# A change to a kernel

A Trainium2 kernel in raw Bass. Each change is traced through the code before it is run; then its result is given, and at the end why.

## The inputs

From the reference program:

~~~python
kernel_name = 'mk_xattn_ffn_d2_seqx_r4_5add20'
~~~

The reference program's inputs, by name, type and shape:

~~~text
x: float32 [4, 512, 256]
ctx_1024: float32 [4, 512, 256]
L0_xattn_W_diff: float32 [256, 256]
L0_xattn_b_diff: float32 [256]
L0_xattn_ln_g: float32 [256]
L0_xattn_ln_b: float32 [256]
L0_xattn_W1: float32 [1024, 256]
L0_xattn_b1: float32 [1024]
L0_xattn_W2: float32 [256, 1024]
L0_xattn_b2: float32 [256]
L0_ffn_W_in: float32 [256, 256]
L0_ffn_b_in: float32 [256]
L0_ffn_W_gate: float32 [256, 8]
L0_ffn_b_gate: float32 [8]
L0_ffn_W1: float32 [8, 256, 1024]
L0_ffn_b1: float32 [8, 1024]
L0_ffn_W2: float32 [8, 1024, 256]
L0_ffn_b2: float32 [8, 256]
L0_ffn_W_out: float32 [256, 256]
L0_ffn_b_out: float32 [256]
L1_xattn_Wq: float32 [256, 256]
L1_xattn_bq: float32 [256]
L1_xattn_Wk: float32 [256, 256]
L1_xattn_bk: float32 [256]
L1_xattn_Wv: float32 [256, 256]
L1_xattn_bv: float32 [256]
L1_xattn_Wo: float32 [256, 256]
L1_xattn_bo: float32 [256]
L1_ffn_w_red: float32 [256, 16]
L1_ffn_wg: float32 [8, 16]
L1_ffn_W1: float32 [8, 256, 512]
L1_ffn_b1: float32 [8, 512]
L1_ffn_W2: float32 [8, 512, 256]
L1_ffn_b2: float32 [8, 256]
~~~

## The kernel

This version passes the check below. Parts that the changes do not touch are left out, as marked.

~~~python
import numpy as np
import concourse.bass as bass
from concourse import mybir
from contextlib import ExitStack
from itertools import islice
F32 = mybir.dt.float32
F32R = mybir.dt.float32r
F16 = mybir.dt.float16
I32 = mybir.dt.int32
U32 = mybir.dt.uint32
ALU = mybir.AluOpType
ACT = mybir.ActivationFunctionType
AX = mybir.AxisListType
NB, TB, P, D = 4, 4, 128, 256
NT = NB * TB
S = 512
E = 8
TOK = 256
SUB = TOK // P
N0 = (2 * NT * P + E * (TOK - 1)) // TOK
N1 = (NT * P + E * (TOK - 1)) // TOK
H0, H1 = 1024, 512
NH, HD = 16, 16
WS = 64.0
VS = 64.0
LNES = float(np.log(1024.0))
class Queue:
    def __init__(self, sem):
        self.sem, self.n, self.items = sem, 0, []
    def __call__(self, fn, *waits, inc=True):
        self.items.append((fn, flat(waits), inc))
        if inc:
            self.n += 1
            return (self.sem, self.n)
        return None
    def last(self):
        return (self.sem, self.n)
    def play(self, eng):
        seen = {}
        for fn, waits, inc in self.items:
            for sem, value in waits:
                if value > seen.get(sem.name, 0):
                    eng.wait_ge(sem, value)
                    seen[sem.name] = value
            made = fn(eng)
            if inc:
                made.then_inc(self.sem, 1)
def flat(waits):
    out = []
    for w in waits:
        if w is None:
            continue
        if isinstance(w, list):
            out += flat(w)
        else:
            out.append(w)
    return out
class Buf:
    def __init__(self, ap, rel=None):
        self.ap, self.rel = ap[(slice(None),) * len(ap.shape)], rel or []
class Ring:
    def __init__(self, aps):
        self.bufs, self.at = [Buf(a) for a in aps], 0
    def take(self):
        b = self.bufs[self.at % len(self.bufs)]
        self.at += 1
        return b
def build(nc, a, out, stop=4):
    ctx = ExitStack()
    with ctx:
        base = [nc.sbuf_base + (-nc.sbuf_base) % 64]
        names = [0]
        def at(off, shape, dt=F32):
            names[0] += 1
            return nc.alloc_sbuf_tensor_at(f"t{names[0]}", shape, dt, offset=off)
        def size(shape, dt):
            n = 2 if dt == F16 else 4
            for s in shape[1:]:
                n *= s
            return n + (-n) % 32
        class Zone:
            def __init__(self, start, length):
                self.start, self.end, self.at = start, start + length, start
            def __call__(self, *shape, dt=F32):
                t = at(self.at, list(shape), dt)
                self.at += size(shape, dt)
                assert self.at <= self.end, (shape, self.at - self.end)
                return t
            def reset(self):
                self.at = self.start
        class Zones:
            def __init__(self, *zones):
                self.zones = zones
            def __call__(self, *shape, dt=F32):
                n = size(shape, dt)
                for z in self.zones:
                    if z.at + n <= z.end:
                        return z(*shape, dt=dt)
                raise AssertionError(("no room", shape, [z.end - z.at for z in self.zones]))
        def sem(name):
            return ctx.enter_context(nc.semaphore(name))
        K = 1024
        b0 = base[0]
        PZ = Zone(b0, 40 * K)
        WA = Zone(PZ.end, 20 * K)
        SZ = Zone(WA.end, 19 * K)
        MZ = Zone(SZ.end, 128 * K)
        assert MZ.end <= nc.sbuf_usable_end, (MZ.end, nc.sbuf_usable_end)
        T = Queue(sem("s_pe"))
        V = Queue(sem("s_dve"))
        A = Queue(sem("s_act"))
        G = Queue(sem("s_pool"))
        Y = Queue(None)
        chans = {}
        def dma(q, name, o, i, *waits):
            if name not in chans:
                chans[name] = [sem("d_" + name), 0]
            c = chans[name]
            c[1] += 16
            s, v = c[0], c[1]
            q(lambda e: e.dma_start(o, i).then_inc(s, 16), *waits, inc=False)
            return (s, v)
        def everyone():
            return [T.last(), V.last(), A.last(), G.last()] + [(c[0], c[1]) for c in chans.values()]
        PB = [ctx.enter_context(nc.psum_tensor(f"pb{i}", [128, 1024], F32)) for i in range(4)]
        def banks(ids):
            return Ring([PB[i // 2][:, i % 2 * 512:i % 2 * 512 + 512] for i in ids])
        def pairs(ids):
            return Ring([PB[i][:, :] for i in ids])
        def held(rings, toks):
            for r in rings:
                for b in r.bufs:
                    b.rel = toks
        X = PZ(128, NT, D)
        ident = PZ(128, 128)
        identh = PZ(128, 128, dt=F16)
        bc_off = PZ.at
        bc = PZ(128, 7, D)
        bgate = PZ(128, E)
        Win_off = PZ.at
        Win = PZ(128, 2, D)
        bin_off = PZ.at
        bin_ = PZ(128, D)
        Wg = PZ(128, 2, E)
        Wout_off = PZ.at
        Wout = PZ(128, 2, D)
        Wqkv = PZ(128, 4, 2, D)
        wred = PZ(128, 2, 16)
        wg8 = PZ(8, 16)
        pp = PZ(128, 16)
        b1m = PZ(128, 64)
        U = PZ(128, 128)
        ones = PZ(128, 128)
        io8 = PZ(128, E)
        ioj = PZ(128, 32)
        W1T = WA(128, 2, H0)
        W2T = WA(128, 8, D)
        WdT = WA(128, 2, D)
        lng, lnb, bdiff, b2a, bout, bo, bv = (bc[:, i, :] for i in range(7))
        ld = {}
        ld["ident"] = dma(Y, "ident", ident[:, :], a["ident"])
        xv = a["x"].rearrange("b (t p) d -> b p t d", p=128)
        cv = a["ctx_1024"].rearrange("b (t p) d -> b p t d", p=128)
        tx = {}
        def load_x(b):
            tx[b] = dma(Y, f"x{b}", X[:, 4 * b:4 * b + 4, :], xv[b])
        def bcast(n):
            return a[n].partition_broadcast(128)
        def loads_p():
            dma(Y, "wp", pp[:, :], a["pp"])
            for i, n in enumerate(["L0_xattn_ln_g", "L0_xattn_ln_b", "L0_xattn_b_diff", "L0_xattn_b2", "L0_ffn_b_out",
                                   "L1_xattn_bo", "L1_xattn_bv"]):
                t = dma(Y, "wp", bc[:, i, :], bcast(n))
            return t
        def loads_a():
            dma(Y, "wa", WdT[:, :, :], a["WdT"])
            dma(Y, "wa", W1T[:, :, :], a["W1T"])
            return dma(Y, "wa", W2T[:, :, :], a["W2T"])
        def loads_b():
            dma(Y, "wb", Win[:, :, :], a["Win"])
            dma(Y, "wb", bin_[:, :], bcast("L0_ffn_b_in"))
            dma(Y, "wb", Wg[:, :, :], a["Wg"])
            dma(Y, "wb", bgate[:, :], bcast("L0_ffn_b_gate"))
            dma(Y, "wb", U[:, :], a["U"])
            dma(Y, "wb", io8[:, :], a["io8"])
            dma(Y, "wb", ioj[:, :], a["ioj"])
            dma(Y, "wb", Wout[:, :, :], a["Wout"])
            return dma(Y, "wb", b1m[:, :], a["b1m0"])
        t_oneset = V(lambda e: e.memset(ones[:, :], 1.0))
        t_idh = V(lambda e: e.tensor_copy(identh[:, :], ident[:, :]), ld["ident"])
        def vts(o, i, s1, s2, o0, o1, *w):
            return V(lambda e: e.tensor_scalar(o, i, s1, s2, o0, o1), *w)
        def vtt(o, x, y, op, *w, q=None):
            return (q or V)(lambda e: e.tensor_tensor(o, x, y, op), *w)
        def vstt(o, x, s, y, o0, o1, *w):
            return V(lambda e: e.scalar_tensor_tensor(out=o, in0=x, scalar=s, in1=y, op0=o0, op1=o1), *w)
        def vcopy(o, i, *w):
            return V(lambda e: e.tensor_copy(o, i), *w)
        def act(o, i, f, *w, bias=0.0, scale=1.0, accum=None):
            if accum is None:
                return A(lambda e: e.activation(o, i, f, bias=bias, scale=scale), *w)
            return A(lambda e: e.activation(o, i, f, bias=bias, scale=scale, accum_out=accum), *w)
        def acopy(o, i, *w):
            return act(o, i, ACT.Copy, *w)
        def mm(o, l, r, st, sp, *w, inc=False, skip=False):
            return T(lambda e: e.matmul(o, l, r, start=st, stop=sp, skip_group_check=skip), *w, inc=inc)
        def tr(o, i, idn, *w, inc=False):
            return T(lambda e: e.transpose(o, i, idn), *w, inc=inc)
        smalls = []
        def rsqrt(v, n, tmp, *w, parts=128):
            y, i1, t1, hv = (tmp[0:parts, k * n:(k + 1) * n] for k in range(4))
            c = V(lambda e: e.tensor_single_scalar(i1.bitcast(I32), v.bitcast(I32), 1, ALU.logical_shift_right), *w)
            vts(hv, v, -0.5, None, ALU.mult, ALU.bypass)
            c = V(lambda e: e.tensor_scalar(y.bitcast(I32), i1.bitcast(I32), -1.0, float(0x5f3759df), ALU.mult, ALU.add), c)
            for _ in range(3):
                c = vtt(t1, y, hv, ALU.mult, c)
                c = vtt(t1, t1, y, ALU.mult, c)
                c = vstt(y, t1, 1.5, y, ALU.add, ALU.mult, c)
            return y, c
        def ln_stats(tiles, zone, *w):
            n = len(tiles)
            st, mv, ve, tmp = zone(128, n, 6), zone(128, n, 2), zone(128, n), zone(128, 4 * n)
            for i, t in enumerate(tiles):
                wi = w[0][i] if isinstance(w[0], list) and len(w[0]) == n and len(w) == 1 else list(w)
                s = V(lambda e, i=i, t=t: e.bn_stats(st[:, i, :], t), wi)
            for i in range(n):
                g = V(lambda e, i=i: e.bn_aggr(mv[:, i, :], st[:, i, :]), s)
            c = vts(ve[:, :], mv[:, :, 1], 1e-5, None, ALU.add, ALU.bypass, g)
            y, c = rsqrt(ve[:, :], n, tmp[:, :], c)
            return [(mv[:, i, 0:1], y[:, i:i + 1]) for i in range(n)], c
        def weave(*gens):
            gens = [g for g in gens if g is not None]
            while gens:
                for g in list(gens):
                    if next(g, gens) is gens:
                        gens.remove(g)
        def beside(main, *sides, drain=True):
            due = [0.0] * len(sides)
            for _ in main:
                for i, (side, rate) in enumerate(sides):
                    due[i] += rate
                    while due[i] >= 1:
                        due[i] -= 1
                        next(side, None)
            for side, _ in sides:
                weave(side if drain else None)
        def pause(n):
            for _ in range(n):
                yield
        def chain(*gens):
            for g in gens:
                yield from g
        def keep(g, box):
            box += (yield from g)
        load_x(0)
        t_wc = dma(Y, "wc", Wqkv[:, 1:3, :, :], a["Wqkv"][:, 1:3])
        PS = Zone(PZ.at, PZ.end - PZ.at)
        ww, d01, pi_keep = PS(128, 3, NT), PS(128, NT), PS(128, 2, NT)
        tei_keep = [PS(1, N0) for _ in range(3)]
        LNZ = Zones(Zone(SZ.start + 16 * K, 3 * K), PS)
        CT = [Buf(MZ(128, 4, D + 1)) for _ in range(2)]
        TQ, TC, LQ, LC = (Buf(MZ(128, 4, D)) for _ in range(4))
        DT = [Buf(MZ(128, 2, S)) for _ in range(2)]
        LT = [Buf(MZ(128, 2, S)) for _ in range(2)]
        ET = [Buf(MZ(128, 4, S)) for _ in range(2)]
        UB = Ring([MZ(128, D)[:, :] for _ in range(2)])
        UT = Ring([MZ(128, 2, 128)[:, :, :] for _ in range(2)])
        XB = [Buf(MZ(128, 4, D))]
        stage = [MZ.at, MZ.at + 8 * K, MZ.at + 12 * K, MZ.at + 16 * K]
        UZ = [Buf(MZ(128, 4, D)) for _ in range(1)] * 2
        Q = [Buf(MZ(128, 4, D)) for _ in range(3)]
        HT = [Buf(MZ(128, 2, S)) for _ in range(2)]
        gt_at = MZ.at
        GT = Ring([MZ(128, S)[:, :] for _ in range(10)])
        FZ = Zone(MZ.at, MZ.end - MZ.at)
        bT, bS, bY = banks([0, 1]), banks([2, 3, 4]), banks([5, 6, 7])
        t_neg = [V(lambda e, c=c: e.memset(c.ap[:, :, D:D + 1], -1.0)) for c in CT]
        st = {}
        def transpose4(ring, tiles, evac, *w):
            k = ring.take()
            for i, t in enumerate(tiles):
                tok = tr(k.ap[:, i * 128:(i + 1) * 128], t, ident[:, :], k.rel, ld["ident"], *w, inc=i == len(tiles) - 1)
            tok = evac(k.ap, tok)
            k.rel = [tok]
            return tok
        def pre(b):
            ct, q = CT[b % 2], Q[b % 3]
            tc = dma(Y, f"c{b % 2}", ct.ap[:, :, 0:D], cv[b], ct.rel)
            sc, tk = ln_stats([X[:, 4 * b + t, :] for t in range(4)], LNZ, tx[b])
            for t in range(4):
                tq = vts(q.ap[:, t, :], X[:, 4 * b + t, :], *sc[t], ALU.subtract, ALU.mult, tk, q.rel)
            yield from pause(2)
            sums, r = LNZ(128, 8), LNZ(128, 24)
            for t in range(4):
                th = act(TC.ap[:, t, :], ct.ap[:, t, 0:D], ACT.Tanh, tc, TC.rel, accum=sums[:, 4 + t:5 + t])
            for t in range(4):
                th = act(TQ.ap[:, t, :], q.ap[:, t, :], ACT.Tanh, tq, TQ.rel, accum=sums[:, t:t + 1])
            yield from pause(3)
            c = vts(r[:, 0:8], sums[:, :], 0.499, 128.0 + 1e-8, ALU.mult, ALU.add, th)
            c = V(lambda e: e.reciprocal(r[:, 0:8], r[:, 0:8]), c)
            vts(r[:, 8:16], r[:, 0:8], 0.499, None, ALU.mult, ALU.bypass, c)
            c = vts(r[:, 16:24], r[:, 0:8], 0.5, None, ALU.mult, ALU.bypass, c)
            yield
            for src, dst, o in ((TQ, LQ, 0), (TC, LC, 4)):
                for t in range(4):
                    tl = act(dst.ap[:, t, :], src.ap[:, t, :], ACT.Ln, c, dst.rel,
                             scale=r[:, 8 + o + t:9 + o + t], bias=r[:, 16 + o + t:17 + o + t])
            yield from pause(3)
            for src, o in ((TQ, 0), (TC, 4)):
                for t in range(4):
                    tp = vts(src.ap[:, t, :], src.ap[:, t, :], r[:, 8 + o + t:9 + o + t], r[:, 16 + o + t:17 + o + t],
                             ALU.mult, ALU.add, tl)
            tr_ = vtt(LQ.ap[:, :, :], LQ.ap[:, :, :], LC.ap[:, :, :], ALU.subtract, tl, q=G)
            td = vtt(TQ.ap[:, :, :], TQ.ap[:, :, :], TC.ap[:, :, :], ALU.subtract, tp)
            TC.rel, LC.rel = [td], [tr_]
            yield from pause(3)
            for c in range(2):
                e1 = transpose4(bT, [TQ.ap[:, t, c * 128:(c + 1) * 128] for t in range(4)],
                                lambda k, tok, c=c: acopy(DT[b % 2].ap[:, c, :], k, tok, DT[b % 2].rel), td)
                yield
            TQ.rel = [T.last()]
            tqb = vtt(q.ap[:, :, :], q.ap[:, :, :], bdiff.unsqueeze(1).to_broadcast([128, 4, D]), ALU.add, t_wp, th, tq, q=G)
            txb = vtt(X[:, 4 * b:4 * b + 4, :], X[:, 4 * b:4 * b + 4, :], lnb.unsqueeze(1).to_broadcast([128, 4, D]),
                      ALU.add, t_wp, tq, q=G)
            for c in range(2):
                e2 = transpose4(bT, [LQ.ap[:, t, c * 128:(c + 1) * 128] for t in range(4)],
                                lambda k, tok, c=c: acopy(LT[b % 2].ap[:, c, :], k, tok, LT[b % 2].rel), tr_)
                yield
            LQ.rel = [T.last()]
            st[b] = dict(tc=tc, e=[e1, e2], tqb=tqb, txb=txb)
        def s_exp(b):
            s = st[b]
            for mc in range(4):
                k = bS.take()
                for c in range(2):
                    tok = mm(k.ap, LT[b % 2].ap[:, c, mc * 128:(mc + 1) * 128], DT[b % 2].ap[:, c, :], c == 0, c == 1,
                             s["e"], k.rel, inc=c == 1)
                te = act(ET[b % 2].ap[:, mc, :], k.ap, ACT.Exp, tok, ET[b % 2].rel, scale=-1.0 / 16)
                k.rel = [te]
                yield
            DT[b % 2].rel = LT[b % 2].rel = [tok]
            s["te"] = te
        def rest(b):
            s, ct, q = st[b], CT[b % 2], Q[b % 3]
            rinv = LNZ(128, 4)
            tf, us = [], []
            for t in range(4):
                k = bY.take()
                for mc in range(4):
                    tok = mm(k.ap[:, 0:D + 1], ET[b % 2].ap[:, mc, t * 128:(t + 1) * 128], ct.ap[:, mc, :], mc == 0, mc == 3,
                             s["te"], s["tc"], t_neg, k.rel, inc=mc == 3)
                u = UB.take()
                c = V(lambda e, k=k, t=t: e.reciprocal(rinv[:, t:t + 1], k.ap[:, D:D + 1]), tok)
                c = vstt(u.ap, k.ap[:, 0:D], rinv[:, t:t + 1], ct.ap[:, t, 0:D], ALU.mult, ALU.add, c, u.rel)
                k.rel = [c]
                us.append((u, c))
                if t % 2 == 1:
                    yield
                    for tt in (t - 1, t):
                        u, c = us[tt]
                        kt = bT.take()
                        for cc in range(2):
                            tok = tr(kt.ap[:, cc * 128:(cc + 1) * 128], u.ap[:, cc * 128:(cc + 1) * 128], ident[:, :], c,
                                     kt.rel, inc=cc == 1)
                        u.rel = [tok]
                        ut = UT.take()
                        ev = acopy(ut.ap, kt.ap[:, 0:256].rearrange("p (c n) -> p c n", c=2), tok, ut.rel)
                        kt.rel = [ev]
                        ky = bY.take()
                        for cc in range(2):
                            tok = mm(ky.ap[:, 0:D], ut.ap[:, cc, :], WdT[:, cc, :], cc == 0, cc == 1, ev, t_wa, ky.rel,
                                     inc=cc == 1)
                        ut.rel = [tok]
                        f = vtt(q.ap[:, tt, :], ky.ap[:, 0:D], q.ap[:, tt, :], ALU.add, tok, s["tqb"])
                        ky.rel = [f]
                        tf.append(f)
                        yield
            ET[b % 2].rel = [tok]
            ct.rel = [T.last(), V.last()]
            sc, tk = ln_stats([q.ap[:, t, :] for t in range(4)], LNZ, tf)
            z = UZ[b % 2]
            for t in range(4):
                tz = vts(z.ap[:, t, :], q.ap[:, t, :], *sc[t], ALU.subtract, ALU.mult, tk, z.rel)
            tfb = vtt(q.ap[:, :, :], q.ap[:, :, :], b2a.unsqueeze(1).to_broadcast([128, 4, D]), ALU.add, tz, q=G)
            yield
            for c in range(2):
                eh = transpose4(bT, [z.ap[:, t, c * 128:(c + 1) * 128] for t in range(4)],
                                lambda k, tok, c=c: vts(HT[b % 2].ap[:, c, :], k, pp[:, c:c + 1], pp[:, 2 + c:3 + c],
                                                        ALU.mult, ALU.add, tok, HT[b % 2].rel), tz)
            z.rel = [T.last()]
            s["eh"], s["tfb"] = eh, tfb
            yield
        def mlp(b):
            s, q = st[b], Q[b % 3]
            gts = []
            for hc in range(8):
                k, g = bS.take(), GT.take()
                for c in range(2):
                    tok = mm(k.ap, W1T[:, c, hc * 128:(hc + 1) * 128], HT[b % 2].ap[:, c, :], c == 0, c == 1, s["eh"],
                             k.rel, inc=c == 1)
                tg = act(g.ap, k.ap, ACT.Gelu, tok, g.rel, bias=pp[:, 4 + hc:5 + hc])
                k.rel = [tg]
                gts.append((g, tg))
                yield
            HT[b % 2].rel = [tok]
            to = []
            for t in range(4):
                k = bY.take()
                for hc in range(8):
                    g, tg = gts[hc]
                    tok = mm(k.ap[:, 0:D], g.ap[:, t * 128:(t + 1) * 128], W2T[:, hc, :], hc == 0, hc == 7, tg, k.rel,
                             inc=hc == 7)
                    if t == 3:
                        g.rel = [(T.sem, T.n + (hc < 7))]
                o = vtt(q.ap[:, t, :], k.ap[:, 0:D], q.ap[:, t, :], ALU.add, tok, s["tfb"])
                k.rel = [o]
                to.append(o)
                yield
            sc, tk = ln_stats([q.ap[:, t, :] for t in range(4)], LNZ, to)
            z = XB[0]
            for t in range(4):
                tz = vstt(z.ap[:, t, :], q.ap[:, t, :], sc[t][0], lng, ALU.subtract, ALU.mult, tk, z.rel)
            q.rel = [tz]
            s["x1"] = []
            for t in range(4):
                tx1 = vstt(X[:, 4 * b + t, :], z.ap[:, t, :], sc[t][1], X[:, 4 * b + t, :], ALU.mult, ALU.add, tz, s["txb"])
                s["x1"].append(tx1)
            z.rel = [tx1]
            yield
        kd = nc.dram_tensor("kd", (NB, 2, 128, 2, S), F32, kind="Internal").ap()
        qd = nc.dram_tensor("qd", (NB, 2, 128, 2, S), F32, kind="Internal").ap()
        md = nc.dram_tensor("md", (NB, NH, S), F32, kind="Internal").ap()
        vd = nc.dram_tensor("vd", (NB, 128, 4, NH, 64), F16, kind="Internal").ap()
        tkd, tvd = {}, {}
        def project(ring, hl, src, wi, bi, c, *w):
            k = ring.take()
            for kk in range(2):
                tok = mm(k.ap, Wqkv[:, wi, kk, c * 128:(c + 1) * 128], src[:, kk, :], kk == 0, kk == 1, *w, k.rel, t_wc if wi == 1 else t_wd,
                         inc=kk == 1)
            hi = hl.ap[:, 0, :]
            th = act(hi, k.ap, ACT.Identity, tok, hl.rel, t_wp, bias=pp[:, bi + c:bi + c + 1])
            tl = vstt(hl.ap[:, 1, :], k.ap, pp[:, bi + c:bi + c + 1], hi.bitcast(F32), ALU.add, ALU.subtract, th, hl.rel)
            k.rel = [tl]
            return th, tl
        ctts = {}
        def kv_load(b):
            ct = KVC.take()
            ctts[b] = ct, dma(Y, f"ctt{b % 2}", ct.ap, a["ctxT"][b], ct.rel)
        def kv(b):
            ct, tct = ctts[b]
            for c in range(2):
                hl = KHL.take()
                th, tl = project(bS, hl, ct.ap, 1, 14, c, tct)
                tw = dma(G, f"kw{c}", kd[b].rearrange("q p c n -> p q c n")[:, :, c, :], hl.ap.bitcast(F32), th, tl)
                tkd[b] = tkd.get(b, []) + [tw]
                hl.rel = [tw]
                yield
            for t in range(4):
                k, f = bY.take(), VF.take()
                for kk in range(2):
                    tok = mm(k.ap[:, 0:D], ct.ap[:, kk, t * 128:(t + 1) * 128], Wqkv[:, 2, kk, :], kk == 0, kk == 1,
                             tct, k.rel, t_wc, inc=kk == 1)
                c = vstt(f.ap, k.ap[:, 0:D], VS, bv64[:, :], ALU.mult, ALU.add, tok, t_bv, f.rel)
                k.rel = [c]
                fv = f.ap.rearrange("p (h d) -> p h d", d=16)
                th = acopy(VAB.ap[:, t, :, 0:16], fv, c, VAB.rel, t_va)
                tl = vtt(VAB.ap[:, t, :, 32:48], fv, VAB.ap[:, t, :, 0:16], ALU.subtract, th)
                f.rel = [tl]
                yield
            ct.rel = [tok]
            if b + 2 < NB:
                kv_load(b + 2)
            tvd[b] = dma(G, f"vw{b}", vd[b], VAB.ap, tl)
            VAB.rel = [tvd[b]]
        gz = Zone(gt_at, 28 * K)
        KVC = Ring([gz(128, 2, S) for _ in range(2)])
        KHL = Ring([gz(128, 2, S, dt=F32R) for _ in range(2)])
        VAB = Buf(gz(128, 4, NH, 64, dt=F16))
        VF = Ring([gz(128, D) for _ in range(2)])
        bv64 = gz(128, D)
        t_wp = loads_p()
        t_bv = vts(bv64[:, :], bv, VS, None, ALU.mult, ALU.bypass, t_wp)
        t0 = V(lambda e: e.memset(VAB.ap[:, :, :, 16:64], 0.0))
        t_va = V(lambda e: e.memset(VAB.ap[:, :, :, 16:17], VS), t0)
        def finish():
            ov = out.rearrange("b (t p) d -> p (b t) d", p=128)
            t = dma(Y, "out", ov, X[:, :, :], everyone())
            Y(lambda e: e.wait_ge(*t), inc=False)
        def emit():
            block = ctx.enter_context(nc.Block())
            @block.sync
            def _(eng):
                Y.play(eng)
            @block.gpsimd
            def _(eng):
                G.play(eng)
            @block.scalar
            def _(eng):
                A.play(eng)
            @block.vector
            def _(eng):
                V.play(eng)
            @block.tensor
            def _(eng):
                T.play(eng)
        buf0 = nc.dram_tensor("buf0", (N0 * TOK, 2 * D), F16, kind="Internal").ap()
        obuf0 = nc.dram_tensor("obuf0", (N0 * TOK, D), F32, kind="Internal").ap()
        buf1 = nc.dram_tensor("buf1", (N1 * TOK, 2 * D), F16, kind="Internal").ap()
        obuf1 = nc.dram_tensor("obuf1", (N1 * TOK, D), F32, kind="Internal").ap()
        def zero_rows(buf, n):
            return dma(Y, buf.tensor.name, buf.rearrange("(j p) d -> p j d", p=128),
                       zt[:, :].unsqueeze(1).to_broadcast([128, n * SUB, 2 * D]), t_zt, T.last())
        class Weights:
            def __init__(self, zone, e1, e2):
                self.w1h, self.w1l = zone(128, e1, dt=F16), zone(128, e1, dt=F16)
                self.w2h, self.w2l = zone(128, e2, dt=F16), zone(128, e2, dt=F16)
                self.t1, self.t2 = [], []
        CH = 1024
        QR, R0, RATE0 = 2, 1.2, 1.55
        SP, MP = (1.4, 1.4), 5
        def split_weights(src, hi, lo, n, ring, tag, *w, late=()):
            toks, ahead, r = [], [], [slice(i * CH, (i + 1) * CH) for i in range(n // CH)]
            def fetch(i):
                s = ring.take()
                ahead.append((s, dma(Y, f"{tag}{ring.at % len(ring.bufs)}", s.ap, src[:, r[i]], s.rel, *w)))
            for i in range(len(ring.bufs)):
                fetch(i)
            yield
            for i in range(len(r)):
                s, td = ahead.pop(0)
                th = act(hi[:, r[i]], s.ap, ACT.Copy, td, *w, *late, scale=WS)
                yield
                tl = vstt(lo[:, r[i]], s.ap, WS, hi[:, r[i]], ALU.mult, ALU.subtract, th, td, *w, *late)
                s.rel = [tl]
                toks = [tl]
                if i + len(ring.bufs) < len(r):
                    fetch(i + len(ring.bufs))
                yield
            return toks
        def routing(ns, idx, nt_max, zone, *w):
            O = [zone(128, NT, E) for _ in range(ns)]
            M = O[0] if ns == 1 else zone(128, NT, E)
            C = [zone(128, NT, E) for _ in range(2)]
            tot, tmp = zone(128, NT, E), zone(128, NT, E)
            sm, smi, cmp, tef = zone(128, 6, E), zone(128, E), zone(1, nt_max, E), zone(1, nt_max)
            tei = [zone(1, nt_max) for _ in range(3)]
            pf, pi = zone(128, ns, NT), zone(128, ns, NT)
            io = io8[:, :].unsqueeze(1).to_broadcast([128, NT, E])
            for s in range(ns):
                c = vtt(O[s][:, :, :], io, idx[:, s, :].unsqueeze(2).to_broadcast([128, NT, E]), ALU.is_equal, *w)
            if ns == 2:
                c = vtt(M[:, :, :], O[0][:, :, :], O[1][:, :, :], ALU.add, c)
            m2 = M[:, :, :].rearrange("p t e -> p (t e)")
            k1, k2 = bY.take(), bY.take()
            mm(k1.ap[:, 0:128], U[:, :], m2, True, True, c, k1.rel, *w)
            tp = mm(k2.ap[:, 0:128], ones[:, :], m2, True, True, k2.rel, t_oneset, inc=True)
            c = vcopy(tot[:, :, :], k2.ap[:, 0:128].rearrange("p (t e) -> p t e", e=E), tp)
            k2.rel = [c]
            cur = tot
            for i, sh in enumerate((1, 2, 4, 8)):
                nx = C[i % 2]
                vcopy(nx[:, 0:sh, :], cur[:, 0:sh, :], c)
                c = vtt(nx[:, sh:, :], cur[:, sh:, :], cur[:, 0:NT - sh, :], ALU.add, c)
                cur = nx
            V(lambda e: e.tensor_scalar(smi[:, :].bitcast(I32), cur[:, NT - 1, :], float(TOK - 1), None, ALU.add, ALU.bypass), c)
            c = V.last()
            c = V(lambda e: e.tensor_single_scalar(smi[:, :].bitcast(I32), smi[:, :].bitcast(I32), 8, ALU.logical_shift_right), c)
            c = vcopy(sm[:, 0, :], smi[:, :].bitcast(I32), c)
            p = 0
            for i, sh in enumerate((1, 2, 4)):
                vcopy(sm[:, i + 1, 0:sh], sm[:, p, 0:sh], c)
                c = vtt(sm[:, i + 1, sh:], sm[:, p, sh:], sm[:, p, 0:E - sh], ALU.add, c)
                p = i + 1
            vtt(sm[:, 4, :], sm[:, 3, :], sm[:, 0, :], ALU.subtract, c)
            ce = vtt(cmp[:, :, :], sm[0:1, 3, :].unsqueeze(1).to_broadcast([1, nt_max, E]),
                     ioj[0:1, 0:nt_max].unsqueeze(2).to_broadcast([1, nt_max, E]), ALU.is_le, c)
            ce = V(lambda e: e.tensor_reduce(tef[:, :], cmp[:, :, :], AX.X, ALU.add), ce)
            return O, M, C, cur, tot, tmp, sm, k1, ce, tef, tei, pf, pi, c
        def positions(ns, r, hc):
            O, M, C, cur, tot, tmp, sm, k1, ce, tef, tei, pf, pi, c = r
            n2 = 2 * hc * 128
# ... lines 582 to 595 left out
        def scatter(buf, rows, pi, ns, tag, *w):
            for t in range(NT):
                for s in range(ns):
                    name = tag
                    chans.setdefault(name, [sem("d_" + name) if name not in chans else chans[name][0], 0])
                    ch = chans[name]
                    ch[1] += 16
                    G(lambda e, t=t, s=s, ch=ch: e.indirect_dma_start(
                        out=buf, out_offset=bass.IndirectOffsetOnAxis(ap=pi[:, s, t:t + 1].bitcast(U32), axis=0),
                        in_=rows[:, t, :], in_offset=None).then_inc(ch[0], 16), *w, inc=False)
            return (ch[0], ch[1])
        def experts(zone, buf, obuf, n, HC, W, func, b1m, b2m, tei, tag, *w, deep=False):
# ... lines 608 to 619 left out
            regs = {}
            def reg(q, key, src, top):
                def go(e):
                    regs[key] = e.value_load(src, min_val=0, max_val=top)
                q(go, *w, inc=False)
            fetched = []
            def fetch(j):
                if j < n:
                    x = xr.take()
                    fetched.append((x, dma(Y, f"{tag}x{xr.at % 2}", x.ap, bv_[j], x.rel, *w)))
# ... lines 630 to 694 left out
            tout, mids = [], None
            fetch(0)
            fetch(1)
            nxt = load(0)
            for j in range(n):
                fetch(j + 2)
                cur = up(j, *nxt)
                if j + 1 < n:
                    nxt = load(j + 1)
                if deep and mids is not None:
                    tout = tout[-1:] + down(j - 1, mids)
                mids = cur
# ... lines 707 to 711 left out
        def gather(obuf, pi, s, t, dst, name, *w):
            chans.setdefault(name, [sem("d_" + name) if name not in chans else chans[name][0], 0])
            ch = chans[name]
            ch[1] += 16
            G(lambda e: e.indirect_dma_start(
                out=dst, out_offset=None, in_=obuf,
                in_offset=bass.IndirectOffsetOnAxis(ap=pi[:, s, t:t + 1].bitcast(U32), axis=0)).then_inc(ch[0], 16),
                *w, inc=False)
            return (ch[0], ch[1])
        W0 = Weights(Zone(MZ.start, 128 * K), E * 2 * H0, E * 2 * H0)
        HL = at(SZ.start, [128, NT, 2 * D], F16)
        rz = Zone(FZ.at, 8 * K)
        XN = HF = Buf(FZ(128, 4, D))
        XT_ = HT_ = Buf(FZ(128, 4, D))
        SR = Ring([FZ(128, CH) for _ in range(2)] + [at(o, [128, CH]) for o in stage])
        zt = FZ(128, 2 * D, dt=F16)
        t_zt = V(lambda e: e.memset(zt[:, :], 0.0))
        lgz, top, idxu = FZ(128, NT, E), FZ(128, NT, 8), FZ(128, NT, 8)
        b2m0 = at(WA.start, [128, E * D])
        SRW = Ring([at(WA.start + 8 * K + 4 * K * i, [128, CH]) for i in range(3)])
        def moe_pre(b):
            sc, tk = ln_stats([X[:, 4 * b + t, :] for t in range(4)], FZ, st[b]["x1"])
            for t in range(4):
                c = vts(XN.ap[:, t, :], X[:, 4 * b + t, :], *sc[t], ALU.subtract, ALU.mult, tk, XN.rel)
            yield from pause(MP)
            xt4 = XT_.ap[:, :, :].rearrange("p a n -> p (a n)").rearrange("p (c n) -> p c n", c=2)
            for c2 in range(2):
                ev = transpose4(bT, [XN.ap[:, t, c2 * 128:(c2 + 1) * 128] for t in range(4)],
                                lambda k, tok: acopy(xt4[:, c2, :], k, tok, XT_.rel), c)
            XN.rel = [T.last()]
            yield from pause(2)
            for t in range(4):
                k = bY.take()
                for c2 in range(2):
                    tok = mm(k.ap[:, 0:D], xt4[:, c2, t * 128:(t + 1) * 128], Win[:, c2, :], c2 == 0, c2 == 1, ev, t_wb,
                             k.rel, inc=c2 == 1)
                th = vtt(HF.ap[:, t, :], k.ap[:, 0:D], bin_[:, :], ALU.add, tok, HF.rel, t_wb)
                k.rel = [th]
                if t % 2:
                    yield
            XT_.rel = [tok]
            hs = HL[:, 4 * b:4 * b + 4, :]
            tc_ = acopy(hs[:, :, 0:D], HF.ap[:, :, :], th)
            ht4 = HT_.ap[:, :, :].rearrange("p a n -> p (a n)").rearrange("p (c n) -> p c n", c=2)
            for c2 in range(2):
                ev = transpose4(bT, [HF.ap[:, t, c2 * 128:(c2 + 1) * 128] for t in range(4)],
                                lambda k, tok: acopy(ht4[:, c2, :], k, tok, HT_.rel), th)
            tl = vtt(hs[:, :, D:2 * D], HF.ap[:, :, :], hs[:, :, 0:D], ALU.subtract, tc_, q=G)
            HF.rel = [T.last(), tl]
            yield from pause(2)
            k = bY.take()
            for t in range(4):
                for c2 in range(2):
                    tok = mm(k.ap[:, t * E:(t + 1) * E], ht4[:, c2, t * 128:(t + 1) * 128], Wg[:, c2, :], c2 == 0, c2 == 1,
                             ev, t_wb, k.rel, inc=c2 == 1)
            HT_.rel = [tok]
            lg = lgz[:, 4 * b:4 * b + 4, :]
            c = vtt(lg, k.ap[:, 0:4 * E].rearrange("p (t e) -> p t e", e=E), bgate[:, :].unsqueeze(1).to_broadcast([128, 4, E]),
                    ALU.add, tok)
            k.rel = [c]
            for t in range(4):
                tt = 4 * b + t
                cm = V(lambda e, tt=tt: e.max(top[:, tt, :], lgz[:, tt, :]), c)
            for t in range(4):
                tt = 4 * b + t
                ci = V(lambda e, tt=tt: e.max_index(idxu[:, tt, :].bitcast(U32), top[:, tt, :], lgz[:, tt, :]), cm)
            st[b]["i"], st[b]["hl"] = ci, tl
            yield
        kvs = chain(*[kv(b) for b in range(NB)])
        def head(b):
            yield from pre(b)
            yield from s_exp(b)
        h0 = head(0)
        kv_load(0)
        next(h0)
        kv_load(1)
        load_x(1)
        t_wa = loads_a()
        load_x(2)
        load_x(3)
        t_wd = dma(Y, "wd", Wqkv[:, ::3, :, :], a["Wqkv"][:, ::3])
        t_wb = loads_b()
        beside(h0, (kvs, 1.0), drain=False)
        for b in range(NB):
            weave(head(b + 1) if b + 1 < NB else None, rest(b), mlp(b - 1) if b else kvs, moe_pre(b - 2) if b >= 2 else None)
            if b == 0:
                done = [*tkd[NB - 1], tvd[NB - 1], T.last(), V.last(), A.last()]
                held((GT,), done)
                XN.rel = XT_.rel = done
            if b == 2:
                tzero0 = zero_rows(buf0, N0)
                tzero1 = zero_rows(buf1, N1)
        free = [T.last(), V.last(), A.last(), G.last()]
        held((SR,), free)
        sp1 = keep(split_weights(a["w1m0"], W0.w1h, W0.w1l, E * 2 * H0, SR, "wm", free), W0.t1)
        beside(mlp(NB - 1), (moe_pre(NB - 2), 1.0), (sp1, SP[0]), drain=False)
        if stop == 1:
            finish()
            emit()
            return
        free = [T.last(), V.last(), A.last(), G.last()]
        tb2 = dma(Y, "b2m0", b2m0[:, :], a["L0_ffn_b2"].rearrange("e d -> (e d)").partition_broadcast(128), free)
        sp2w = list(free)
        sp2 = keep(split_weights(a["w2m0"], W0.w2h, W0.w2l, E * 2 * H0, SRW, "wp", free, late=sp2w), W0.t2)
        beside(moe_pre(NB - 1), (sp1, SP[1]), drain=False)
        cis, hls = [st[b]["i"] for b in range(NB)], [st[b]["hl"] for b in range(NB)]
        idxf = rz(128, 2, NT)
        c = vcopy(idxf[:, :, :], idxu[:, :, 0:2].bitcast(U32).rearrange("p t s -> p s t"), cis, hls)
        c1 = vtt(d01[:, :], top[:, :, 1], top[:, :, 0], ALU.subtract, cis)
        c1 = act(d01[:, :], d01[:, :], ACT.Exp, c1)
        c1 = vts(ww[:, 2, :], d01[:, :], 1.0, None, ALU.add, ALU.bypass, c1)
        c1 = V(lambda e: e.reciprocal(ww[:, 0, :], ww[:, 2, :]), c1)
        tw = vtt(ww[:, 1, :], d01[:, :], ww[:, 0, :], ALU.mult, c1)
# ... lines 825 to 829 left out
        txo = [vtt(X[:, 4 * b:4 * b + 4, :], X[:, 4 * b:4 * b + 4, :], bout.unsqueeze(1).to_broadcast([128, 4, D]),
                   ALU.add, cis, q=G) for b in range(NB)]
        weave(sp1)
        sp2w += [*W0.t1, tpos, te0, tw, tzero0, tzero1]
        weave(sp2)
        ez = Zones(Zone(SZ.start, 16 * K), Zone(WA.start + 8 * K, 12 * K), Zone(SZ.start + 16 * K, 3 * K))
        te0 = experts(ez, buf0, obuf0, N0, 8, W0, ACT.Relu, b1m, b2m0, tei0, "e0", tsc, te0, tb2, t_wb, W0.t2)
        bar = everyone()
        cz = Zones(Zone(WA.start, 18 * K), Zone(SZ.start, 16 * K))
        GB = Ring([at(MZ.start + 64 * K + 2 * K * i, [128, 2, D]) for i in range(NT)])
        MO = Ring([cz(128, 4, D) for _ in range(2)])
        MT = Ring([cz(128, 2, S) for _ in range(2)])
# ... lines 842 to 882 left out
        def norms(bs):
            sc, tk = ln_stats([X[:, 4 * b + t, :] for b in bs for t in range(4)], LZ, [t for b in bs for t in st[b]["x2"]])
            shift = LZ(128, len(sc))
            for i, (m, r) in enumerate(sc):
                ts = vstt(shift[:, i:i + 1], m, -1.0, r, ALU.mult, ALU.mult, tk)
            for i, b in enumerate(bs):
                st3[b]["ln"] = sc[4 * i:4 * i + 4], shift[:, 4 * i:4 * i + 4], ts
# ... lines 890 to 938 left out
        def load_v(b):
            st3[b]["v"] = dma(Y, f"va{b % 2}", VA[b % 2].ap, vd[b], tvd[b], VA[b % 2].rel)
            yield
        def maxima(b, ahead=None):
            s, mx = st3[b], MXB[b % 2]
            for half in range(2):
# ... lines 945 to 967 left out
        LAG, RATE, GAP = 4, 1.1, 3
        def attend(b, share):
            s, va = st3[b], VA[b % 2]
            cxv = CX.ap.rearrange("p a n -> p (a n)").rearrange("p (t h d) -> p t h d", t=4, h=NH)
            pend, late, box = [], [], {"n": 0}
            def av(j, h, kp, eh, el, th, tl):
                if kp == 0:
                    box["ko", j] = bO[j].take()
# ... lines 976 to 991 left out
            def norm(at, g, o, ev):
# ... lines 993 to 1003 left out
                return vtt(dst, dst, tm.ap, ALU.add, c1, c2)
            def split(n, e32, eh, el, t32, th, h, kp):
                if th is None:
                    th = vcopy(eh.ap, e32.ap, t32, eh.rel)
                tl = vtt(el.ap, e32.ap, eh.ap, ALU.subtract, th, t32, el.rel, q=V if n % 8 in share[1] else G)
                e32.rel = [tl]
                pend.append((h % 2, h, kp, eh, el, th, tl))
# ... lines 1011 to 1047 left out
            s["tail"] = tail(b, pend, late, av, norm, ring)
        def tail(b, pend, late, av, norm, ring):
            s = st3[b]
            while pend:
# ... lines 1052 to 1077 left out
        QS = [MZ(128, 8, S, dt=F32R) for _ in range(2)]
        KS = [MZ(128, NH, S, dt=F32R) for _ in range(2)]
        VA = [Buf(MZ(128, 4, NH, 64, dt=F16), bar) for _ in range(2)]
        EZ = Zones(Zone(WA.start, 18 * K), Zone(SZ.start, 16 * K))
        E32 = Ring([EZ(128, 2, S) for _ in range(3)])
        EH = Ring([EZ(128, 2, S, dt=F16) for _ in range(LAG + 2)])
        EL = Ring([EZ(128, 2, S, dt=F16) for _ in range(LAG + 1)])
        LZ = Zone(bin_off, K)
        MT_off, QHL_off, CX_off = WA.start + 18 * K, MZ.at, MZ.at + 4 * K
        QHL = [Buf(MZ(128, 2, S, dt=F32R), bar)]
        CX = Buf(MZ(128, 4, D), bar)
        QHL.append(Buf(at(MZ.at, [128, 2, S], F32R), bar))
        XN_ = Buf(MZ(128, 4, D), bar)
        XTR = Ring([MZ(128, 2, S) for _ in range(1)])
        MT_ = Buf(at(MT_off, [128, S], F32R), bar)
        AZ = Zone(SZ.start + 16 * K, 3 * K)
        MXB = [AZ(128, 4, NH) for _ in range(2)]
        RC, RD = Ring([AZ(128, 4, 2, 1) for _ in range(2)]), Ring([AZ(128, 4, 2, 16) for _ in range(2)])
        ebias, zero = AZ(128, 1), AZ(128, 32)
        OS = Ring([at(Win_off, [128, S]), at(Wout_off, [128, S])])
# ... lines 1098 to 1100 left out
        tz = V(lambda e: e.memset(MT_.ap[32:33, :].bitcast(F32), 0.0), bar)
        t1row = V(lambda e: e.memset(MT_.ap[64:65, :].bitcast(F32), 1.0), bar)
        t_ln = V(lambda e: e.memset(ebias[:, :], LNES), bar)
        def clear(i, q, *w):
            qrel[i, 0] = qrel[i, 1] = [q(lambda e: e.memset(QS[i][:, :, :].bitcast(F32), 0.0), *w)]
            t0 = acopy(KS[i][:, :, :].rearrange("p h (a n) -> p (h a) n", n=32), zero[:, :].unsqueeze(1).to_broadcast([128, NH * 16, 32]), tz0, *w)
            for j in range(2):
                t0_ = dma(Y, f"one{i}", KS[i][64 * j + 48:64 * j + 49, :, :].bitcast(F32).rearrange(
                    "o (p j) n -> o p j n", j=2)[:, :, j, :],
                    MT_.ap[64:65, :].bitcast(F32).unsqueeze(1).to_broadcast([1, 8, S]), t0, t1row)
            krel[i, 0] = krel[i, 1] = [t0_]
            load_qk(i, "k")
            weave(load_v(i))
# ... lines 1114 to 1117 left out
        def load_half(b, half):
            load_qk(b, "q", half)
            load_qk(b, "k", half)
# ... lines 1121 to 1129 left out
        clear(1, G, [b.rel for b in GB.bufs])
        m0 = maxima(0)
        weave(islice(m0, 33))
        def second_q():
            yield from qprep(1)
            load_qk(1, "q")
        EZ1 = Zones(Zone(WA.start, 18 * K), Zone(SZ.start, 16 * K))
        KS_off, VA_off = MZ.start + 32 * K, MZ.start + 96 * K
        BZ = Zone(bc_off, 5 * K)
# ... lines 1139 to 1144 left out
        WZ = Zone(KS_off, 64 * K)
# ... lines 1146 to 1201 left out
        def gates(bs):
            for b in bs:
                yield from gate(b)
        def up_weights():
            SR1.bufs[0].rel = SR1.bufs[1].rel = VA[0].rel
            yield from keep(split_weights(a["w1m1"], W1.w1h, W1.w1l, E * 2 * H1, SR1, "wn", bar3), W1.t1)
        bO = [Ring([PB[0][64 * j:64 * j + 64, 512:1024]]) for j in range(2)]
        bM, bS = banks([2, 3]), pairs([2, 3])
# ... lines 1210 to 1237 left out
        for _ in range(LAG):
# ... lines 1239 to 1256 left out
        GB = Ring([at(MZ.start + 16 * K + K * i, [128, D]) for i in range(NT)])
# ... lines 1258 to 1270 left out
    def kmaj(w, k):
        return c(w.reshape(k, 128, w.shape[-1]).transpose(1, 0, 2))
    def heads(w):
        return w.reshape(-1, 4, 2, 2, 16).transpose(0, 2, 3, 4, 1).reshape(w.shape)
# ... lines 1275 to 1285 left out
    pp = np.zeros((128, 16), f)
# ... lines 1287 to 1308 left out
def kernel(**inputs):
    import concourse.bacc as bacc
    from concourse.bass_utils import run_bass_kernel_spmd
    arrays = layouts({n: np.asarray(x) for n, x in inputs.items()})
    nc = bacc.Bacc("TRN2", target_bir_lowering=False, num_devices=1)
    aps = {n: nc.dram_tensor("in_" + n, x.shape, mybir.dt.from_np(x.dtype), kind="ExternalInput").ap()
           for n, x in arrays.items()}
    out = nc.dram_tensor("out_0", (NB, S, D), F32, kind="ExternalOutput").ap()
    build(nc, aps, out)
    r = run_bass_kernel_spmd(nc, [{"in_" + n: x for n, x in arrays.items()}], core_ids=[0])
    return r.results[0]["out_0"]
~~~

## The check

Each version is built for the chip and then run in the instruction-level simulator with its race detector on. The run must end, and the outputs must be finite and agree with the reference within bounds. A version can fail by a data race, a semaphore race, a deadlock, NaN or inf, wrong values, a read of memory that it has not written, or a refusal by the build. The simulator fills memory that was never written with NaN and refuses most reads of bytes that still belong to an earlier tile.

## Change 1, to the kernel above

~~~diff
--- before.py
+++ after.py
@@ -153,8 +153,8 @@
         ones = PZ(128, 128)
         io8 = PZ(128, E)
         ioj = PZ(128, 32)
-        W1T = WA(128, 2, H0)
-        W2T = WA(128, 8, D)
+        W1x = [WA(128, 2 * H0, dt=F16) for _ in range(2)]
+        W2x = [WA(128, 8 * D, dt=F16) for _ in range(2)]
         WdT = WA(128, 2, D)
         lng, lnb, bdiff, b2a, bout, bo, bv = (bc[:, i, :] for i in range(7))
         ld = {}
@@ -173,9 +173,7 @@
                 t = dma(Y, "wp", bc[:, i, :], bcast(n))
             return t
         def loads_a():
-            dma(Y, "wa", WdT[:, :, :], a["WdT"])
-            dma(Y, "wa", W1T[:, :, :], a["W1T"])
-            return dma(Y, "wa", W2T[:, :, :], a["W2T"])
+            return dma(Y, "wa", WdT[:, :, :], a["WdT"])
         def loads_b():
             dma(Y, "wb", Win[:, :, :], a["Win"])
             dma(Y, "wb", bin_[:, :], bcast("L0_ffn_b_in"))
@@ -269,9 +267,10 @@
         stage = [MZ.at, MZ.at + 8 * K, MZ.at + 12 * K, MZ.at + 16 * K]
         UZ = [Buf(MZ(128, 4, D)) for _ in range(1)] * 2
         Q = [Buf(MZ(128, 4, D)) for _ in range(3)]
-        HT = [Buf(MZ(128, 2, S)) for _ in range(2)]
+        HT = [Buf(MZ(128, 2, 2, S, dt=F16)) for _ in range(2)]
         gt_at = MZ.at
-        GT = Ring([MZ(128, S)[:, :] for _ in range(10)])
+        G32 = Ring([MZ(128, S)[:, :] for _ in range(2)])
+        GT = Ring([MZ(128, 2, S, dt=F16) for _ in range(8)])
         FZ = Zone(MZ.at, MZ.end - MZ.at)
         bT, bS, bY = banks([0, 1]), banks([2, 3, 4]), banks([5, 6, 7])
         t_neg = [V(lambda e, c=c: e.memset(c.ap[:, :, D:D + 1], -1.0)) for c in CT]
@@ -385,22 +384,34 @@
             yield
             for c in range(2):
                 eh = transpose4(bT, [z.ap[:, t, c * 128:(c + 1) * 128] for t in range(4)],
-                                lambda k, tok, c=c: vts(HT[b % 2].ap[:, c, :], k, pp[:, c:c + 1], pp[:, 2 + c:3 + c],
-                                                        ALU.mult, ALU.add, tok, HT[b % 2].rel), tz)
-            z.rel = [T.last()]
-            s["eh"], s["tfb"] = eh, tfb
+                                lambda k, tok, c=c: vts(z.ap[:, :, c * 128:(c + 1) * 128], k.rearrange("p (t n) -> p t n", t=4),
+                                                        pp[:, c:c + 1], pp[:, 2 + c:3 + c], ALU.mult, ALU.add, tok), tz)
+            ht = HT[b % 2]
+            zc = z.ap.rearrange("p t (c n) -> p c t n", c=2)
+            hi, lo = (ht.ap[:, i, :, :].rearrange("p c (t n) -> p c t n", t=4) for i in range(2))
+            for c in range(2):
+                th = acopy(hi[:, c], zc[:, c], eh, ht.rel)
+            for c in range(2):
+                tl = vtt(lo[:, c], zc[:, c], hi[:, c], ALU.subtract, th, eh, ht.rel, q=G)
+            z.rel = [tl]
+            s["eh"], s["tfb"] = [th, tl], tfb
             yield
         def mlp(b):
             s, q = st[b], Q[b % 3]
             gts = []
             for hc in range(8):
-                k, g = bS.take(), GT.take()
-                for c in range(2):
-                    tok = mm(k.ap, W1T[:, c, hc * 128:(hc + 1) * 128], HT[b % 2].ap[:, c, :], c == 0, c == 1, s["eh"],
-                             k.rel, inc=c == 1)
-                tg = act(g.ap, k.ap, ACT.Gelu, tok, g.rel, bias=pp[:, 4 + hc:5 + hc])
+                k, g32, g = bS.take(), G32.take(), GT.take()
+                seq = [(W1x[w], i, c) for w, i in ((0, 0), (1, 0), (0, 1)) for c in range(2)]
+                for n, (w, i, c) in enumerate(seq):
+                    off = c * H0 + hc * 128
+                    tok = mm(k.ap, w[:, off:off + 128], HT[b % 2].ap[:, i, c, :], n == 0, n == 5, s["eh"], t_w1,
+                             k.rel, inc=n == 5)
+                tg = act(g32.ap, k.ap, ACT.Gelu, tok, g32.rel, bias=pp[:, 4 + hc:5 + hc], scale=1.0 / WS)
                 k.rel = [tg]
-                gts.append((g, tg))
+                th = vcopy(g.ap[:, 0, :], g32.ap, tg, g.rel)
+                tl = vtt(g.ap[:, 1, :], g32.ap, g.ap[:, 0, :], ALU.subtract, th, tg, g.rel, q=G)
+                g32.rel = [tl]
+                gts.append((g, [th, tl]))
                 yield
             HT[b % 2].rel = [tok]
             to = []
@@ -408,11 +419,12 @@
                 k = bY.take()
                 for hc in range(8):
                     g, tg = gts[hc]
-                    tok = mm(k.ap[:, 0:D], g.ap[:, t * 128:(t + 1) * 128], W2T[:, hc, :], hc == 0, hc == 7, tg, k.rel,
-                             inc=hc == 7)
+                    for n, (i, w) in enumerate(((0, 0), (0, 1), (1, 0))):
+                        tok = mm(k.ap[:, 0:D], g.ap[:, i, t * 128:(t + 1) * 128], W2x[w][:, hc * D:(hc + 1) * D],
+                                 hc == 0 and n == 0, hc == 7 and n == 2, tg, t_w2, k.rel, inc=hc == 7 and n == 2)
                     if t == 3:
                         g.rel = [(T.sem, T.n + (hc < 7))]
-                o = vtt(q.ap[:, t, :], k.ap[:, 0:D], q.ap[:, t, :], ALU.add, tok, s["tfb"])
+                o = vstt(q.ap[:, t, :], k.ap[:, 0:D], 1.0 / WS, q.ap[:, t, :], ALU.mult, ALU.add, tok, s["tfb"])
                 k.rel = [o]
                 to.append(o)
                 yield
@@ -472,6 +484,26 @@
                 kv_load(b + 2)
             tvd[b] = dma(G, f"vw{b}", vd[b], VAB.ap, tl)
             VAB.rel = [tvd[b]]
+        CH = 1024
+        def split_weights(src, hi, lo, n, ring, tag, *w, late=()):
+            toks, ahead, r = [], [], [slice(i * CH, (i + 1) * CH) for i in range(n // CH)]
+            def fetch(i):
+                s = ring.take()
+                ahead.append((s, dma(Y, f"{tag}{ring.at % len(ring.bufs)}", s.ap, src[:, r[i]], s.rel, *w)))
+            for i in range(min(len(ring.bufs), len(r))):
+                fetch(i)
+            yield
+            for i in range(len(r)):
+                s, td = ahead.pop(0)
+                th = act(hi[:, r[i]], s.ap, ACT.Copy, td, *w, *late, scale=WS)
+                yield
+                tl = vstt(lo[:, r[i]], s.ap, WS, hi[:, r[i]], ALU.mult, ALU.subtract, th, td, *w, *late)
+                s.rel = [tl]
+                toks = [tl]
+                if i + len(ring.bufs) < len(r):
+                    fetch(i + len(ring.bufs))
+                yield
+            return toks
         gz = Zone(gt_at, 28 * K)
         KVC = Ring([gz(128, 2, S) for _ in range(2)])
         KHL = Ring([gz(128, 2, S, dt=F32R) for _ in range(2)])
@@ -515,28 +547,8 @@
                 self.w1h, self.w1l = zone(128, e1, dt=F16), zone(128, e1, dt=F16)
                 self.w2h, self.w2l = zone(128, e2, dt=F16), zone(128, e2, dt=F16)
                 self.t1, self.t2 = [], []
-        CH = 1024
-        QR, R0, RATE0 = 2, 1.2, 1.55
+        QR, R0, RATE0 = 3, 1.3, 1.6
         SP, MP = (1.4, 1.4), 5
-        def split_weights(src, hi, lo, n, ring, tag, *w, late=()):
-            toks, ahead, r = [], [], [slice(i * CH, (i + 1) * CH) for i in range(n // CH)]
-            def fetch(i):
-                s = ring.take()
-                ahead.append((s, dma(Y, f"{tag}{ring.at % len(ring.bufs)}", s.ap, src[:, r[i]], s.rel, *w)))
-            for i in range(len(ring.bufs)):
-                fetch(i)
-            yield
-            for i in range(len(r)):
-                s, td = ahead.pop(0)
-                th = act(hi[:, r[i]], s.ap, ACT.Copy, td, *w, *late, scale=WS)
-                yield
-                tl = vstt(lo[:, r[i]], s.ap, WS, hi[:, r[i]], ALU.mult, ALU.subtract, th, td, *w, *late)
-                s.rel = [tl]
-                toks = [tl]
-                if i + len(ring.bufs) < len(r):
-                    fetch(i + len(ring.bufs))
-                yield
-            return toks
         def routing(ns, idx, nt_max, zone, *w):
             O = [zone(128, NT, E) for _ in range(ns)]
             M = O[0] if ns == 1 else zone(128, NT, E)
@@ -725,7 +737,6 @@
         XT_ = HT_ = Buf(FZ(128, 4, D))
         SR = Ring([FZ(128, CH) for _ in range(2)] + [at(o, [128, CH]) for o in stage])
         zt = FZ(128, 2 * D, dt=F16)
-        t_zt = V(lambda e: e.memset(zt[:, :], 0.0))
         lgz, top, idxu = FZ(128, NT, E), FZ(128, NT, 8), FZ(128, NT, 8)
         b2m0 = at(WA.start, [128, E * D])
         SRW = Ring([at(WA.start + 8 * K + 4 * K * i, [128, CH]) for i in range(3)])
@@ -781,6 +792,11 @@
         def head(b):
             yield from pre(b)
             yield from s_exp(b)
+        t_w1, t_w2 = [], []
+        SR0 = Ring([at(gz.at + 4 * K * i, [128, CH]) for i in range(3)])
+        assert gz.at + 12 * K <= MZ.end
+        sp0 = chain(keep(split_weights(a["W1T"].rearrange("p c n -> p (c n)"), *W1x, 2 * H0, SR0, "wa1"), t_w1),
+                    keep(split_weights(a["W2T"].rearrange("p c n -> p (c n)"), *W2x, 8 * D, SR0, "wa2"), t_w2))
         h0 = head(0)
         kv_load(0)
         next(h0)
@@ -790,15 +806,17 @@
         load_x(2)
         load_x(3)
         t_wd = dma(Y, "wd", Wqkv[:, ::3, :, :], a["Wqkv"][:, ::3])
+        next(sp0)
         t_wb = loads_b()
         beside(h0, (kvs, 1.0), drain=False)
         for b in range(NB):
-            weave(head(b + 1) if b + 1 < NB else None, rest(b), mlp(b - 1) if b else kvs, moe_pre(b - 2) if b >= 2 else None)
+            weave(head(b + 1) if b + 1 < NB else None, rest(b), mlp(b - 1) if b else kvs, None if b else sp0, moe_pre(b - 2) if b >= 2 else None)
             if b == 0:
                 done = [*tkd[NB - 1], tvd[NB - 1], T.last(), V.last(), A.last()]
-                held((GT,), done)
+                held((GT, G32), done)
                 XN.rel = XT_.rel = done
             if b == 2:
+                t_zt = V(lambda e: e.memset(zt[:, :], 0.0), t_w2)
                 tzero0 = zero_rows(buf0, N0)
                 tzero1 = zero_rows(buf1, N1)
         free = [T.last(), V.last(), A.last(), G.last()]
~~~

### Trace

1. The hunks in order.
- W1T and W2T (fp32) become two F16 hi/lo pairs, W1x and W2x, in WA; loads_a keeps only WdT on channel "wa".
- HT becomes F16 [2,2,S]; GT becomes G32 (2 fp32 slots) plus 8 F16 slots.
- rest: the transposed block is evacuated into z itself, then split into HT hi (ACT) and lo (Pool); z.rel changes.
- mlp: six F16 matmuls per hc, Gelu with scale 1/WS, hi/lo split, three matmuls per hc in the second layer, output scaled by 1/WS.
- split_weights moves up and gains a min(); QR, R0, RATE0 change.
- The zt memset moves to b == 2. SR0 (3 slots at gz.at), sp0, t_w1, t_w2 and channels wa1*, wa2* are new; G32 is held.

2. Space. WA: 4 x 4096 + WdT 2048 = 18432 of 20480 bytes, as before. HT: 2*2*512*2 = 4096 each, unchanged. G32 4096 + GT 8 x 2048 = 20480, equal to ten slots of 2048. No offset moves.

3. Where does SR0 lie? MZ offsets: CT 2 x 4128 = 8256; TQ..LC 16384, to 24640; DT, LT 16384, to 41024; ET 16384, to 57408; UB, UT 4096, to 61504; XB 65600; UZ 69696; Q 81984; HT 90176 = gt_at. gz holds KVC 8192, KHL 8192, VAB 8192, VF 2048, bv64 1024 = 27648, so gz.at = 117824 and SR0 ends at 130112 <= 131072; the assert holds. FZ starts at 110656: XN to 114752, XT_ to 118848, SR slots to 127040, zt to 128064, lgz, top, idxu to 129600, then the ln_stats scratch of moe_pre. SR0 overlaps the tail of XT_, both FZ slots of SR, zt, lgz, top, idxu and that scratch.

4. Are those overlaps ordered? First the weave at b == 0 drains sp0, so every SR0 read is issued before `done` takes V.last() and A.last().
- XT_: `XN.rel = XT_.rel = done` covers it.
- SR: `held((SR,), free)` comes later still.
- zt: the memset waits t_w2, the last vector lo op, and runs on the same queue as the earlier ones.
- lgz, top, idxu and scratch are vector writes. Vector's bn_stats in moe_pre(0) waits x1 of mlp(0), a vector token far beyond t_w2. ACT's SR0 reads are each waited by the following tl through th, and the DMA writes through td.
All are closed.

5. t_w1 and t_w2 start as empty lists, and flat() copies them when an instruction is issued. mlp(0) first runs at b == 1, after `keep` has filled both. Each holds the last tl, which waits the last th; the in-order semaphore counts cover chunk 0 as well. The waits are live.

6. The weight DMAs. W1 has 2048/1024 = 2 chunks and min(3,2) = 2 fetches: slot 0 on "wa11", slot 1 on "wa12". W2: slot 2 on "wa20", then slot 0 on "wa21", waiting s.rel, the tl of W1 chunk 0, set before the chain reaches W2. Each channel carries one DMA, so a wait at 16 has one meaning. "wa" carries WdT alone. That the host arrays W1T and W2T flatten under "p c n -> p (c n)" depends on layouts, which is partly left out.

7. Does the sync queue close a cycle? The "wa21" fetch waits a vector tl whose own waits are only wa11 and an ACT copy. Instructions are appended after the tokens they wait on, so every wait points backwards in issue order. No deadlock arises here.

8. The evacuation into z, c = 0. Four PE transposes read z[:, t, 0:128] waiting tz; the vts waits tok of the last one and writes z[:, :, 0:128]. For c = 1, PE reads z[:, t, 128:256] while vector may still write columns 0:128, which are disjoint bytes. The second vts waits its own tok. The bank release `k.rel = [tok]` is unchanged. Layout: k is [feature, (t n)], stored at z[p, t, c*128+n]; zc[:, c] is [p, t, n]; hi[:, c] is HT[p, 0, c, (t n)]. This matches the old HT[:, c, :].

9. Who else touches z? Pool's tfb touches q only. The write over tz's data is ordered through tz, PE, tok. The acopy ops wait eh, the second vts, which covers the first on the vector count. Pool's lo waits the last th and eh. UZ is one Buf for both parities, so rest(b+1)'s tz waits z.rel = [tl]; tl is the second Pool op, and it follows th, eh and the transposes. The first Pool op has the lower count. `z.rel = [T.last()]` was removed and is implied by this chain.

10. HT reuse. rest(2) writes HT[0] waiting ht.rel, set by mlp(0) at b == 1 as the token of the last first-layer matmul (inc at n == 5). mlp waits s["eh"] = [th, tl]. HT lies below gt_at, clear of the gz buffers.

11. G32 and GT. At hc = 0, 1 Gelu waits `done`. At hc = 2 slot 0 waits g32.rel = tl of hc 0, which waited th, so both readers are finished. Pool's tl reads hi after th and g32 after tg, both in SBUF. GT has 8 slots, so mlp(b+1) takes the same ones; g.rel is set at t == 3 as T.n + (hc < 7). For hc < 7 no increment has been issued in the group, so T.n + 1 should be the group's closing matmul. mm calls between hc = 0 and 7 are not separated by a yield, so that is so. mlp(b) is drained before mlp(b+1) starts, so rel is set in time.

12. PSUM groups. First layer: start at n == 0, stop at n == 5, 512 columns in one bank. Second layer: 24 matmuls, one start, one stop, no yield inside. Both operands are F16 in every product. The vstt has one PSUM input, as the Trainium skill's page "PSUM — Partial Sum Buffer" allows for VectorE.

13. Values. First layer: hi*hi + Wlo*hi + Whi*lo of weights times 64; Gelu computes func(scale*in + bias), so 1/64 undoes WS before the bias. Offsets c*H0 + hc*128 and hc*D match the flattened layouts. The second layer pairs (g hi, W hi), (g hi, W lo), (g lo, W hi) and rescales by 1/WS. Only lo*lo, near 2^-22 relative, is dropped.

14. zt after the move. zero_rows waits t_zt and T.last(); t_zt is assigned in build's scope just before. Later WA reuse (b2m0, SRW) waits `free`, which includes T.last() after mlp(3). The SR `stage` slots cover HT and wait the earlier `free`. stage[3] = 61504 + 16384 = 77888, ending at 81984, so the slots stop below HT; that corrects the sentence before. W0 in MZ: w1h 0 to 32768, w1l to 65536, as before.

15. QR, R0, RATE0 are used only in lines left out, so their effect is not traced. Pool gains work in mlp(3), and the second `free` includes G.last().

16. Weighing. No fault was found in the printed lines. The riskiest new access is SR0 lying over XT_, zt and the routing buffers, closed by `XN.rel = XT_.rel = done` and the t_w2 wait on the memset. The untraced risk is QR = 3 in the omitted lines. The version is expected to pass.

Verdict before the run: it passes the check (chance of passing: 66 in 100).

### Result

The version passed the check.

## Why change 1 passed

A near version read memory that it had not written, or went out of bounds:

~~~text
RuntimeError: Attempt to read data for sbuf tensor t84_132 (id: 89) accessed memory that's potentially conflicting with
  - t94_142 (line 75, 
~~~

From that version to this one:

~~~diff
--- before.py
+++ after.py
@@ -738,5 +738,4 @@
         SR = Ring([FZ(128, CH) for _ in range(2)] + [at(o, [128, CH]) for o in stage])
         zt = FZ(128, 2 * D, dt=F16)
-        t_zt = V(lambda e: e.memset(zt[:, :], 0.0))
         lgz, top, idxu = FZ(128, NT, E), FZ(128, NT, 8), FZ(128, NT, 8)
         b2m0 = at(WA.start, [128, E * D])
@@ -818,4 +817,5 @@
                 XN.rel = XT_.rel = done
             if b == 2:
+                t_zt = V(lambda e: e.memset(zt[:, :], 0.0), t_w2)
                 tzero0 = zero_rows(buf0, N0)
                 tzero1 = zero_rows(buf1, N1)
~~~

The weakest place is `SR0 = Ring([at(gz.at + 4 * K * i, [128, CH]) for i in range(3)])`. In MZ offsets gz.at is 117824, so slot 2 spans 126016 to 130112 and covers all of zt (127040 to 128064). The "wa20" fetch writes W2 chunk 0 there.

`t_zt = V(lambda e: e.memset(zt[:, :], 0.0), t_w2)` at b == 2 keeps this right. t_w2 is the last vector `tl` of sp0; its count covers the earlier `tl` that read slot 2, which waited that slot's DMA and ACT copy. zt is therefore zeroed after the slot's last use, and zero_rows waits t_zt.

The near version kept the memset at zt's allocation, and "wa20" carries no wait on it. Counting `at` calls gives t84 = zt and t94 = slot 2 of SR0, the two tensors in the message. The only read of zt in the printed lines is zero_rows' DMA. The rule is the message's: bytes last written under another tensor may as a rule not be read as zt. The overlap comes from the code.

In the original kernel the early memset was safe because the gz buffers end at 117824, below zt. On a chip the near version would likely copy weight bytes into buf0 and buf1 instead of zeros; the effect on outputs is not run.

The trace in hindsight. Steps 3 and 4 decided it: the overlap of SR0 with zt was counted correctly and closed by the t_w2 wait.

The count of the `stage` slots in step 14 is false: "stage[3] = 61504 + 16384 = 77888, ending at 81984, so the slots stop below HT". `stage` is taken after XB, at 65600, so stage[3] spans 81984 to 86080, which is HT[0]. The four slots cover UZ, Q[1], Q[2] and HT[0]. HT[0] is last read by mlp(2), issued before `held((SR,), free)`, so the order holds.

Steps 6 and 15 rested on left-out lines (layouts; QR, R0, RATE0). The pass settles both doubts for the simulator only.

To carry over. When a change places a staging ring at a raw offset with `at`, list every buffer inside its byte range and check, for each one that is read after the ring's use, that its initialising write, such as a memset, waits the ring's last use and precedes that buffer's first read.
